# A change to a kernel

A Trainium2 kernel in raw Bass. Each change is traced through the code before it is run; then its result is given, and at the end why.

## The inputs

The reference program's inputs, by name, type and shape:

~~~text
x: float32 [8, 112, 256]
ctx_1024: float32 [8, 375, 256]
mask_BxS2_ik0: int32 [8, 375]
mask_BxS2_bk0: bool [8, 375]
mask_SxS2_bk1: bool [112, 375]
g_xattn: float32 [2]
g_ffn: float32 [2]
L0_xattn_w_q: float32 [256, 256]
L0_xattn_w_kv: float32 [256, 512]
L0_xattn_w_proj: float32 [256, 256]
L0_xattn_b_proj: float32 [256]
L0_xattn_g_x: float32 [256]
L0_xattn_b_x: float32 [256]
L0_xattn_g_kv: float32 [256]
L0_xattn_b_kv: float32 [256]
L0_ffn_clip_x: float32 [1]
L0_ffn_clip_down: float32 [1]
L0_ffn_w_gate: float32 [704, 256]
L0_ffn_w_up: float32 [704, 256]
L0_ffn_w_down: float32 [256, 704]
L1_xattn_Wq: float32 [256, 256]
L1_xattn_Wk: float32 [256, 256]
L1_xattn_Wv: float32 [256, 256]
L1_xattn_Wo: float32 [256, 256]
L1_xattn_bo: float32 [256]
L1_ffn_w_gate: float32 [704, 256]
L1_ffn_w_up: float32 [704, 256]
L1_ffn_w_down: float32 [256, 704]
~~~

## The kernel

This version passes the check below. Parts that the changes do not touch are left out, as marked.

~~~python
from contextlib import ExitStack
import concourse.bass as bass
from concourse import mybir
F32 = mybir.dt.float32
BF16 = mybir.dt.bfloat16
I32 = mybir.dt.int32
U32 = mybir.dt.uint32
U8 = mybir.dt.uint8
ALU = mybir.AluOpType
ACT = mybir.ActivationFunctionType
AX = mybir.AxisListType
NB, SQ, D = 8, 112, 256
SK, KC, KP = 375, 3, 125
H, HD = 16, 16
NF, FP, FC = 704, 768, 6
HALF = D // 128
GROUP = 4
NS = 3
STEPS = KC * (H // GROUP)
BLK = 16
WCOLS = FC * D
NBUF = 3
MW = -(-SK // 4)
EPS = 1e-5
QMAX = 127.0
SPLIT_TERMS = [(0, 0), (1, 0), (2, 0), (0, 1), (1, 1), (0, 2)]
ROWS_QK = HD * len(SPLIT_TERMS)
ROWS_S = ROWS_QK + 3
# ... lines 29 to 32 left out
ROUND_INT = 1.5 * 2.0 ** 23
ROUND_FP4 = 2.0 ** 22
WHALF = FC * D // 2
# ... lines 36 to 40 left out
BANK_OF = {"Q": (0,), "K": (1, 0), "V": (0, 1, 0), "X": (1, 1), "QX": (0,)}
A_BANK, OUT_BANK = 1, 2
class Batch:
    def __init__(self, i, c):
        self.i, self.c = i, c
        self.n = i * NBUF + c
        self.buf = c % NBUF
        self.turn = i + c // NBUF
        self.reused = not isinstance(i, int) or c >= NBUF
    def shift(self, k):
        return Batch(self.i, self.c + k)
class Fp4Tiles:
    def __init__(self, step, steps, take, parts, n):
        self.step, self.steps, self.n = step, steps, n
        self.src, self.norm, self.const, self.grid = (take(parts, [n]) for _ in range(4))
        self.scale, self.inv = (take(parts, [n // BLK]) for _ in range(2))
        self.wide = [parts, n // BLK, BLK]
    def blocks(self, tile):
# ... lines 59 to 79 left out
def build_program(nc, a, out):
    ctx = ExitStack()
    with ctx:
        def sb(name, shape, dt=F32):
            return ctx.enter_context(nc.sbuf_tensor(name, shape, dt))
        def sem(name):
            return ctx.enter_context(nc.semaphore(name))
        psum = ctx.enter_context(nc.psum_tensor("psum", [128, 8, 512], F32))
        banks = [psum[:, i, :] for i in range(8)]
# ... lines 89 to 95 left out
        ident = sb("ident", [128, 128])
        identb = sb("identb", [128, GROUP, 128], BF16)
        ones = sb("ones", [128, 128])
        graw = sb("graw", [128, 6])
        gates = sb("gates", [128, 6])
        ln_m = sb("ln_m", [SQ, NB + 1])
        ln_r = sb("ln_r", [SQ, NB + 1])
        x_stat = sb("x_stat", [SQ, NB, 6])
        ctx_m = sb("ctx_m", [KP, (NB + 1) * KC])
        ctx_r = sb("ctx_r", [KP, (NB + 1) * KC])
        lt = [sb(f"ln_tmp{i}", [128, NB * KC]) for i in range(4)]
        w_q = [sb(f"w_q{l}", [128, HALF, D]) for l in range(2)]
        w_k = [sb(f"w_k{l}", [128, HALF, D]) for l in range(2)]
        w_v = [sb(f"w_v{l}", [128, HALF, D]) for l in range(2)]
# ... lines 110 to 117 stand in the diff
        gm = sb("gm", [128, 16])
        w4 = [sb(f"w4_{n}", [128, WCOLS]) for n in range(3)]
        w4_const = sb("w4_const", [128, WHALF])
        w4_scale = sb("w4_scale", [128, WHALF // BLK])
        w4_inv = sb("w4_inv", [128, WHALF // BLK])
        w4_tiny = sb("w4_tiny", [1, 2])
        ARENA = 27400
        arena = sb("arena", [128, ARENA])
        at = [0]
        def take(parts, dims, dt=F32):
            n = 1
            for d in dims:
                n *= d
            size = {F32: 1, I32: 1, U32: 1, BF16: 2, U8: 4}[dt]
            words = -(-n // size)
            words += words % 2
            v = arena[0:parts, at[0]:at[0] + words]
            at[0] += words
            assert at[0] <= ARENA, at[0]
            v = (v if dt == F32 else v.bitcast(dt))[:, 0:n]
            if len(dims) > 1:
                names = "abcd"[:len(dims)]
                v = v.rearrange(f"p ({' '.join(names)}) -> p {' '.join(names)}",
# ... lines 141 to 146 stand in the diff
        k32 = take(128, [HALF, SK])
        kr = take(128, [HALF, SK])
        kparts = take(128, [3, HALF, SK], BF16)
# ... lines 150 to 155 stand in the diff
        pr = [take(KP, [GROUP * SQ]) for _ in range(3)]
# ... lines 157 to 176 stand in the diff
        m_one = take(1, [H * SK], BF16)
        m_int = take(NB + 2, [SK], I32)
        m_bytes = take(NB + 2, [MW], I32)
        m_keep = take(NB + 2, [SK])
        m_rows = take(NB + 2, [5, SK], BF16)
        mqk_bytes = take(SQ, [MW], I32)
        at[0] = 0
# ... lines 184 to 187 left out
        hT = take(128, [FC, NB * SQ])
        hr = take(128, [FC, NB * SQ])
        hq = take(128, [FC, NB * SQ], BF16)
        sil = [take(128, [NB * SQ // 2]) for _ in range(2)]
# ... lines 192 to 197 stand in the diff
        f_zq = take(SQ, [D])
        f_zT = take(128, [HALF, SQ])
        f_sil = take(SQ, [NF])
# ... lines 201 to 207 stand in the diff
        step = sem("vector_step")
        gexp_ready, var_ready, std_ready = sem("gexp_ready"), sem("var_ready"), sem("std_ready")
        w0_scaled, bias_mm, bias_ready = sem("w0_scaled"), sem("bias_mm"), sem("bias_ready")
# ... lines 211 to 217 stand in the diff
        for l in range(2):
            attn.append({n: sem(f"{n}_{l}") for n in (
                "ctx_normed", "xn_ready", "xT_mm", "xT_ready", "cT_mm", "cT0_ready", "cT1_ready", "k_mm",
# ... lines 221 to 225 left out
            for n in ("ctx_loaded", "rows_loaded"):
                attn[l][n] = [sem(f"{n}{i}_{l}") for i in range(NBUF)]
        g0 = {n: sem(f"ffn0_{n}") for n in ("col_ready", "colT_mm", "max_ready", "bc_mm", "zq_ready", "zT_mm",
                                            "zT0_ready", "zT1_ready", "gate_mm", "up_mm", "sil_ready", "h_ready", "hq_ready",
                                            "down_mm", "y_done", "diag_ready", "sd_mm")}
        g1 = {n: sem(f"ffn1_{n}") for n in ("pad_ready", "zstep", "zq_ready", "zT_mm", "zT_ready", "gate_mm", "up_mm", "sil_ready",
                                            "hstep", "habs_ready", "hqa_ready", "hqb_ready", "hT_mm", "hT_ready", "down_mm", "y_ready")}
        y_stored = sem("y_stored")
# ... lines 234 to 248 stand in the diff
                sp.dma_start(w4[n][:, :], a[f"ffn1_{n}"]).then_inc(ffn_w_loaded[1], 16)
            for n in range(2):
                sp.wait_ge(one_row, n + 1)
# ... lines 252 to 257 left out
            for l in range(2):
                s = attn[l]
                def load(b):
                    if b.reused and l == 0:
                        sp.wait_ge(s["k32_ready"], (b.n - 2) * HALF)
                    elif b.reused:
                        sp.wait_ge(s["v_mm"], (b.n - 2) * KC)
                    src = a["ctx_T" if l else "ctx_n"][bass.ds(b.n, 1)].rearrange("a p n -> p (a n)")
                    dst = craw[b.buf][:, 0:HALF * SK] if l else craw[b.buf][0:KP, :]
                    sp.dma_start(dst, src).then_inc(s["ctx_loaded"][b.buf], 16)
                    sp.dma_start(keepb[b.buf], keep_scr[l, bass.ds(b.n, 1), :].to_broadcast([128, SK])
                                 ).then_inc(s["ctx_loaded"][b.buf], 16)
                def spread(b):
# ... lines 271 to 283 left out
                    if l == 0:
                        sp.dma_start(kx[b.buf][ROWS_QK:ROWS_S], fill_scr[bass.ds(b.n, 1)].rearrange("a r n -> r a n")
                                     .to_broadcast([3, H, SK])).then_inc(s["rows_loaded"][b.buf], 16)
# ... lines 287 to 291 left out
                def iteration(b, behind, here, ahead, far):
                    if far:
                        load(b.shift(3))
                    if ahead:
                        spread(b.shift(1))
                    if here:
                        sp.wait_ge(s["nmT_ready"], b.n + 1)
# ... lines 299 to 317 stand in the diff
                    sp.wait_ge(s["ctx_loaded"][n % NBUF], (n // NBUF + 1) * 32)
            with sp.Fori(0, NB) as b:
                sp.wait_ge(g1["y_ready"], b + 1)
# ... lines 321 to 323 left out
        def _(pool):
            pool.memset(ident[:, :], 0.0).then_inc(ident_ready, 1)
            pool.memset(identb[:, :, :], 0.0).then_inc(ident_ready, 1)
# ... lines 327 to 334 left out
                    pool.wait_ge(one_stored, 16)
                pool.memset(m_one, value).then_inc(one_row, 1)
            for l in range(2):
# ... lines 338 to 344 stand in the diff
                    pool.wait_ge(g0["y_done"], NB)
                for i in range(NBUF):
                    pool.memset(vx[i][:, :, :, HD:], 1.0).then_inc(const_step, 1)
                pool.memset(nparts, 0.0).then_inc(ones_beside_v[l], 1)
                def split(b, whole, parts, rest, high, resid, mid, low, stored):
                    pool.wait_ge(s[high], b.n + 1)
                    pool.tensor_tensor(rest, whole, parts[:, 0], ALU.subtract).then_inc(s[resid], 1)
# ... lines 352 to 355 left out
                    pool.tensor_tensor(parts[:, 2], rest, parts[:, 1], ALU.subtract).then_inc(s[low], 1)
# ... lines 357 to 359 left out
                def iteration(b, behind, here, ahead, far):
# ... lines 361 to 365 left out
                    if quantise_weights:
                        w = w4[b.c - 1][:, bass.ds(b.i * WHALF, WHALF)]
                        blocks, wide = w.rearrange("p (r n) -> p r n", n=BLK), [128, WHALF // BLK, BLK]
                        pool.wait_ge(w4_scaled, b.n)
                        carry()
                        pool.tensor_tensor(blocks, blocks, w4_inv[:, :].unsqueeze(2).to_broadcast(wide), ALU.mult
                                           ).then_inc(w4_pool, 1)
                        pool.wait_ge(w4_const_ready, b.n)
                        pool.wait_ge(w4_pool, b.n * 3 - 2)
                        carry()
                        pool.tensor_tensor(w, w4_const[:, :], w, ALU.add).then_inc(w4_pool, 1)
                        pool.wait_ge(w4_pool, b.n * 3 - 1)
                        carry()
                        pool.tensor_tensor(w, w4_const[:, :], w, ALU.subtract).then_inc(w4_pool, 1)
                        pool.wait_ge(w4_pool, b.n * 3)
                        carry()
                        pool.tensor_tensor(blocks, blocks, w4_scale[:, :].unsqueeze(2).to_broadcast(wide), ALU.mult
                                           ).then_inc(w4_ready, 1)
# ... lines 384 to 391 left out
            def rescale_iteration(b, behind, here, ahead, far):
                if here:
# ... lines 394 to 396 left out
                    half = f_h.wide[1] // 2
# ... lines 398 to 402 left out
            pool.wait_ge(g1["pad_ready"], 1)
            rescale_z(0, True)
            rescale_z(1, False)
# ... lines 406 to 424 stand in the diff
                    bank = prep[BANK_OF.get(kind, (0,) * 4)[k]]
                    if kind == "QX":
                        act.wait_ge(s["xT_mm"], m.n + 1)
                        act.activation(xT, bank[:, 0:HALF * SQ].rearrange("p (f n) -> p f n", f=HALF), ACT.Copy
                                       ).then_inc(s["xT_ready"], 1)
                    elif kind == "X" and l == 0:
                        act.wait_ge(s["cT_mm"], m.n * 2 + k + 1)
                        act.activation(ctxT0[:, k, :], bank[:, 0:SK], ACT.Copy).then_inc(s[f"cT{k}_ready"], 1)
                    elif kind == "Q":
                        act.wait_ge(s["q_mm"], m.n + 1)
                        if m.reused or m.c:
                            act.wait_ge(s["ql_ready"], m.n)
                        for f in range(HALF):
# ... lines 438 to 443 stand in the diff
                    elif kind in ("kh", "qh"):
                        src, parts, name, halves = (k32, kparts, "k", HALF) if kind == "kh" else (q32, qparts, "q", HALF)
# ... lines 446 to 448 left out
                        act.activation(parts[:, 0], src, ACT.Copy).then_inc(s[name + "h_ready"], 1)
                    elif kind in ("km", "qm"):
                        src, parts, name = (kr, kparts, "k") if kind == "km" else (qr, qparts, "q")
                        act.wait_ge(s[name + "r_ready"], m.n + 1)
                        act.activation(parts[:, 1], src, ACT.Copy).then_inc(s[name + "m_ready"], 1)
                def iteration(b, behind, here, ahead, far):
                    t, m = b.shift(-1), b.shift(1)
                    for kind, k, stage in steps(behind, here, ahead, far):
                        if kind == "A":
# ... lines 458 to 460 left out
                            act.activation(nmT, s_bank[A_BANK][0:3 * H, :].bitcast(BF16)[:, 0:SQ], ACT.Copy).then_inc(s["nmT_ready"], 1)
                        elif kind == "T":
                            act.wait_ge(s["t_mm"], t.n * STEPS + k + 1)
                            act.activation(pr[k % 3], t_bank[k % 2][0:KP, 0:GROUP * SQ], ACT.Exp).then_inc(s["p_ready"], 1)
                        elif kind == "W" and k == 1 and l == 0:
                            act.wait_ge(w4_pool, b.n * 3 - 2)
                            act.wait_ge(ffn_w_loaded[1], 48)
# ... lines 468 to 474 stand in the diff
                    for kind, k, stage in steps(False, False, False, True):
# ... lines 476 to 484 stand in the diff
            act.activation(zT[:, 0, :], banks[0].bitcast(BF16)[:, 0:NB * SQ], ACT.Copy).then_inc(g0["zT0_ready"], 1)
            for n in range(2 * FC):
# ... lines 487 to 489 left out
                act.activation(sil[n % 2], banks[2 * (n % 3)][:, 0:NB * SQ // 2], ACT.Silu,
                               scale=s_w0[0][:, n // 2:n // 2 + 1]).then_inc(g0["sil_ready"], 1)
            act.wait_ge(var_ready, 5)
            act.activation(lt[3][0:SQ, 0:NB], lt[2][0:SQ, 0:NB], ACT.Sqrt).then_inc(std_ready, 1)
            attention(1)
            act.wait_ge(var_ready, 6)
            act.activation(lt[3][0:SQ, 0:NB], lt[2][0:SQ, 0:NB], ACT.Sqrt).then_inc(std_ready, 1)
# ... lines 497 to 520 left out
        def _(dve):
            count = [0]
            def chain(instruction):
                instruction.then_inc(step, 1)
                count[0] += 1
                dve.wait_ge(step, count[0])
            def moments(stat, parts, n, mean, var):
                m0, v0, m1, v1 = (stat[:, :, j] for j in (1, 2, 4, 5))
                d, q = lt[0][0:parts, 0:n], lt[1][0:parts, 0:n]
                dve.tensor_tensor(mean, m0, m1, ALU.add)
                dve.tensor_tensor(q, v0, v1, ALU.add)
                chain(dve.tensor_tensor(d, m0, m1, ALU.subtract))
                dve.tensor_scalar(mean, mean, 0.5, None, ALU.mult)
                dve.tensor_scalar(q, q, 1.0 / D, None, ALU.mult)
                chain(dve.tensor_tensor(d, d, d, ALU.mult))
                chain(dve.scalar_tensor_tensor(q, d, 0.25, q, ALU.mult, ALU.add))
                dve.tensor_scalar(var, q, EPS, None, ALU.add).then_inc(var_ready, 1)
# ... lines 538 to 541 left out
            dve.memset(ctx_r[:, NB * KC:(NB + 1) * KC], 0.0)
            dve.wait_ge(x_loaded, 16)
            for b in range(NB):
                last = dve.bn_stats(x_stat[:, b, :], x[:, b, :])
            chain(last)
            ve = lt[2][0:SQ, 0:NB]
# ... lines 548 to 570 stand in the diff
            dve.tensor_scalar(m_rows[:, 1, :], m_bytes.bitcast(U8)[:, 0:SK], 0.0, None, ALU.is_equal)
            for r in range(3):
# ... lines 573 to 611 stand in the diff
                    if kind == "K":
                        dve.wait_ge(s["k_mm"], m.n * HALF + k + 1)
                        if m.reused or m.c:
                            dve.wait_ge(s["kl_ready"], m.n)
                        dve.wait_ge(s["ctx_loaded"][m.buf], (m.turn + 1) * 32)
                        dve.scalar_tensor_tensor(k32[:, k, :], prep[BANK_OF[kind][k]][:, 0:SK], b_k[l][:, k:k + 1], keepb[m.buf],
                                                 ALU.add, ALU.mult).then_inc(s["k32_ready"], 1)
                def normalise(m, k):
                    if k == 0:
                        if m.reused or m.c:
                            dve.wait_ge(s["xT_mm"], m.n)
                        dve.tensor_scalar(xn, x[:, bass.ds(m.n, 1), :].rearrange("p a n -> p (a n)"),
                                          ln_m[:, bass.ds(m.n, 1)], ln_r[:, bass.ds(m.n, 1)],
                                          ALU.subtract, ALU.mult).then_inc(s["xn_ready"], 1)
                    elif l == 0:
                        c = k - 1
                        if c == 0:
                            dve.wait_ge(s["ctx_loaded"][m.buf], (m.turn + 1) * 32)
                        dve.tensor_scalar(craw[m.buf][0:KP, c * D:(c + 1) * D], craw[m.buf][0:KP, c * D:(c + 1) * D],
                                          ctx_m[:, bass.ds(m.n * KC + c, 1)], ctx_r[:, bass.ds(m.n * KC + c, 1)],
                                          ALU.subtract, ALU.mult).then_inc(s["ctx_normed"], 1)
                def iteration(b, behind, here, ahead, far):
                    t, m = b.shift(-1), b.shift(1)
                    for kind, k, stage in steps(behind, here, ahead, far):
                        if kind == "N":
                            normalise(b.shift(2), k)
                        elif kind == "W" and k == 0 and l == 0:
                            w = w4[b.c - 1][:, bass.ds(b.i * WHALF, WHALF)]
                            n0 = (b.n - 1) * 3
                            dve.wait_ge(w4_ready, b.n)
                            dve.wait_ge(ffn_w_loaded[1], 48)
                            dve.tensor_reduce(w4_scale[:, :], w.rearrange("p (r n) -> p r n", n=BLK), AX.X, ALU.max,
                                              apply_absolute_value=True).then_inc(w4_step, 1)
# ... lines 645 to 647 left out
                            dve.reciprocal(w4_inv[:, :], w4_scale[:, :]).then_inc(w4_step, 1)
# ... lines 649 to 654 left out
                        elif kind == "S":
                            dve.wait_ge(s["s_mm"], b.n * H + k + 1)
                            if l == 0:
                                dve.tensor_reduce(nmax[:, k:k + 1], s_bank[k % NS][0:SQ, 0:SK],
                                                  AX.X, ALU.max, negate=True).then_inc(s["nmax_ready"], 1)
                            else:
                                dve.memset(carrier[:, k % NS:k % NS + 1], 0.0)
# ... lines 662 to 667 stand in the diff
                                    dve.tensor_scalar(nmax, nmax, INF / 10, None, ALU.min).then_inc(s["nsplit"], 1)
                                else:
# ... lines 670 to 675 left out
                                dve.tensor_tensor(nres, nmax, nparts[:, 0:H], ALU.subtract).then_inc(s["nsplit"], 1)
                                dve.wait_ge(s["nsplit"], n0 + 3)
                                dve.tensor_copy(nparts[:, H:2 * H], nres).then_inc(s["nsplit"], 1)
# ... lines 679 to 684 stand in the diff
                            dve.wait_ge(s["norm_step"], t.n * 2 + 1)
                            dve.memset(gm[0:1, 15:16], 0.0)
# ... lines 687 to 690 left out
                        elif kind == "OUT":
                            dve.wait_ge(s["out_mm"], t.n + 1)
                            xt = x[:, bass.ds(t.n, 1), :].rearrange("p a n -> p (a n)")
                            dve.scalar_tensor_tensor(xt, s_bank[OUT_BANK][0:SQ, 0:D], gates[0:SQ, l:l + 1], xt,
# ... lines 695 to 701 stand in the diff
                    for k in range(1 + KC):
                        normalise(Batch(0, c), k)
# ... lines 704 to 711 stand in the diff
                for b in range(NB):
                    last = dve.bn_stats(x_stat[:, b, :], x[:, b, :])
                chain(last)
                moments(x_stat[:, :, :], SQ, NB, ln_m[:, 0:NB], ve)
                dve.wait_ge(std_ready, n_std)
                chain(dve.reciprocal(ln_r[:, 0:NB], lt[3][0:SQ, 0:NB]))
            def global_max(n, parts, scale_of, scale, inverse):
                dve.wait_ge(g0["colT_mm"], n + 1)
                dve.tensor_reduce(gm[0:1, 1:2], prep[1][0:1, 0:parts], AX.X, ALU.max).then_inc(g0["max_ready"], 1)
# ... lines 721 to 728 left out
            dve.tensor_reduce(gm[0:SQ, 0:1], z, AX.XY, ALU.max, apply_absolute_value=True).then_inc(g0["col_ready"], 1)
# ... lines 730 to 732 left out
            dve.tensor_scalar(zq, z, ROUND_INT, None, ALU.subtract).then_inc(g0["zq_ready"], 1)
# ... lines 734 to 738 left out
            dve.tensor_copy(gm[0:1, 13:14], gm[0:1, 2:3]).then_inc(g0["diag_ready"], 1)
            dve.wait_ge(g0["zT_mm"], 2)
            dve.tensor_copy(zT[:, 1, :], banks[1].bitcast(BF16)[:, 0:NB * SQ]).then_inc(g0["zT1_ready"], 1)
            NH = NB * SQ // 2
            for n in range(2 * FC):
                f, hf = divmod(n, 2)
# ... lines 745 to 752 left out
            dve.tensor_reduce(gm[:, 0:1], gm[:, 4:4 + FC], AX.X, ALU.max).then_inc(g0["col_ready"], 1)
# ... lines 754 to 757 left out
            for q in range(4):
                cols = slice(q * 2 * SQ, (q + 1) * 2 * SQ)
                chain(dve.tensor_scalar(hr[:, :, cols], hT[:, :, cols], gm[:, 11:12], QMAX, ALU.mult, ALU.min))
                chain(dve.tensor_scalar(hT[:, :, cols], hr[:, :, cols], -QMAX - 1.0, ROUND_INT, ALU.max, ALU.add))
                dve.tensor_scalar(hq[:, :, cols], hT[:, :, cols], ROUND_INT, None, ALU.subtract).then_inc(g0["hq_ready"], 1)
            for b in range(NB):
                dve.wait_ge(g0["down_mm"], b + 1)
                chain(dve.tensor_tensor(yt[b % 2], banks[b % 4][0:SQ, 0:D], sd_bc, ALU.mult))
                dve.tensor_tensor(x[:, b, :], x[:, b, :], yt[b % 2], ALU.add).then_inc(g0["y_done"], 1)
# ... lines 767 to 773 left out
            def quantise(chains, b, behind):
# ... lines 775 to 818 left out
                if chains[0][0] is f_h:
                    half = f_h.wide[1] // 2
# ... lines 821 to 826 left out
            def finish(m):
                dve.wait_ge(g1["down_mm"], m + 1)
                dve.scalar_tensor_tensor(f_o[:, bass.ds(m, 1), :].rearrange("p a n -> p (a n)"), banks[7][0:SQ, 0:D],
                                         gates[0:SQ, 3:4], tokens(m), ALU.mult, ALU.add).then_inc(g1["y_ready"], 1)
# ... lines 831 to 835 left out
            quantise([(f_z, 0)], 0, False)
            quantise([(f_z, 1)], 0, False)
# ... lines 838 to 844 stand in the diff
                        last = pe.matmul(banks[0][:, col * HALF + f:col * HALF + f + 1],
                                         w_raw[:, kk, lo + 128 * f:lo + 128 * f + 128], vecs[:, v, kk:kk + 1],
                                         start=kk == 0, stop=kk == HALF - 1)
            last.then_inc(bias_mm, 1)
            pe.wait_ge(bias_ready, 1)
            for kk in range(HALF):
# ... lines 851 to 865 stand in the diff
                    return craw[m.buf][:, 0:HALF * SK].rearrange("p (f n) -> p f n", f=HALF) if l else ctxT0
                def prep_step(kind, k, m):
                    bank = prep[BANK_OF.get(kind, (0,) * 4)[k]]
                    if kind == "QX":
                        pe.wait_ge(s["xn_ready"], m.n + 1)
                        if m.reused or m.c:
                            pe.wait_ge(s["v_ready"], m.n * KC)
# ... lines 873 to 875 left out
                    elif kind == "X" and l == 0:
                        if k == 0:
                            pe.wait_ge(s["ctx_normed"], m.n * KC + KC)
                            if m.reused or m.c:
                                pe.wait_ge(s["v_ready"], m.n * KC - 1)
# ... lines 881 to 892 left out
                    elif kind == "K":
# ... lines 894 to 897 left out
                        else:
                            pe.wait_ge(s["ctx_loaded"][m.buf], (m.turn + 1) * 32)
# ... lines 900 to 903 left out
                    elif kind == "V":
                        if k == 0:
                            pe.wait_ge(s["k32_ready"], (m.n + 1) * HALF)
                        elif k == 2:
                            pe.wait_ge(s["v_ready"], m.n * KC + 1)
# ... lines 909 to 912 left out
                def iteration(b, behind, here, ahead, far):
                    t, m = b.shift(-1), b.shift(1)
                    for kind, k, stage in steps(behind, here, ahead, far):
                        if kind == "A":
                            pe.wait_ge(s["nmax_split"], b.n + 1)
# ... lines 918 to 923 stand in the diff
                                pe.wait_ge(s["nmax_ready"], b.n * H + k + 1 - NS)
                            if k == A_BANK and (b.reused or b.c):
# ... lines 926 to 928 left out
                            rows = ROWS_QK if l else ROWS_S
                            dst = s_bank[k % NS][0:SQ, 0:SK]
# ... lines 931 to 946 left out
                        elif kind == "PV":
                            c, g = divmod(k, H // GROUP)
                            pe.wait_ge(s["p_ready"], t.n * STEPS + k + 1)
                            if k == 0:
                                pe.wait_ge(s["o_ready"], t.n + 1)
                                pe.wait_ge(s["v_ready"], (t.n + 1) * KC)
# ... lines 953 to 957 left out
                        elif kind == "OUT":
# ... lines 959 to 961 left out
                            for g in range(GROUP):
                                last = pe.matmul(s_bank[OUT_BANK][0:SQ, 0:D], oT[:, g, :], w_o[l][:, g, :], start=g == 0, stop=g == GROUP - 1)
# ... lines 964 to 973 stand in the diff
                    for kind, k, stage in steps(False, False, False, True):
                        prep_step(kind, k, Batch(0, c))
                pipeline(pe, iteration)
            def global_max(n, parts):
                pe.wait_ge(g0["col_ready"], n + 1)
                pe.transpose(prep[1][0:1, 0:parts], gm[0:parts, 0:1], ident[0:parts, 0:parts]).then_inc(g0["colT_mm"], 1)
                pe.wait_ge(g0["max_ready"], n + 1)
# ... lines 981 to 995 stand in the diff
                    last = pe.transpose(banks[kk].bitcast(BF16)[:, b * SQ:(b + 1) * SQ], zq[:, b, kk * 128:kk * 128 + 128],
                                        identb[0:SQ, 0, 0:SQ])
                last.then_inc(g0["zT_mm"], 1)
            pe.wait_ge(g0["diag_ready"], 1)
            for f in range(HALF):
                last = pe.matmul(banks[6][0:SQ, f * 128:f * 128 + 128], ones[:, 0:SQ], diag[:, f, :], start=True, stop=True)
# ... lines 1002 to 1005 left out
            for n in range(2 * FC):
                f, hf = divmod(n, 2)
# ... lines 1008 to 1015 left out
            for b in range(NB):
                pe.wait_ge(g0["hq_ready"], b // 2 + 1)
                if b >= 4:
                    pe.wait_ge(g0["y_done"], b - 3)
# ... lines 1020 to 1030 left out
            def ffn_iteration(b, behind, here, ahead, far):
# ... lines 1032 to 1052 left out
                if behind:
                    pe.wait_ge(g1["hT_ready"], 2 * b)
                    for f in range(FC):
                        last = pe.matmul(banks[7][0:SQ, 0:D], f_hT[:, f, :], wT1[2][:, f * D:(f + 1) * D], start=f == 0, stop=f == FC - 1)
# ... lines 1057 to 1074 stand in the diff
    from concourse.bass_utils import run_bass_kernel_spmd
    v = {k: np.asarray(t) for k, t in inputs.items()}
    def rows(w):
# ... lines 1078 to 1117 left out
~~~

## The check

Each version is built for the chip and then run in the instruction-level simulator with its race detector on. The run must end, and the outputs must be finite and agree with the reference within bounds. A version can fail by a data race, a semaphore race, a deadlock, NaN or inf, wrong values, a read of memory that it has not written, or a refusal by the build. The simulator fills memory that was never written with NaN and refuses most reads of bytes that still belong to an earlier tile.

## Change 1, to the kernel above

~~~diff
--- before.py
+++ after.py
@@ -110,8 +110,10 @@
         w_o = [sb(f"w_o{l}", [128, GROUP, D]) for l in range(2)]
         b_q = [sb(f"b_q{l}", [128, HALF]) for l in range(2)]
         b_k = [sb(f"b_k{l}", [128, HALF]) for l in range(2)]
-        wT0 = [sb(f"wT0_{n}", [128, WCOLS], BF16) for n in range(3)]
+        w8 = [sb(f"w8_{n}", [128, WCOLS], BF16) for n in range(3)]
         wT1 = [sb(f"wT1_{n}", [128, WCOLS]) for n in range(3)]
+        w8_max = sb("w8_max", [128, FC])
+        w8_inv = sb("w8_inv", [128, FC])
         s_w0 = [sb(f"s_w0_{n}", [128, FC]) for n in range(3)]
         maskqk = sb("maskqk", [SQ, SK], BF16)
         carrier = sb("carrier", [1, NS])
@@ -141,6 +143,7 @@
                                 **{k: d for k, d in zip(names[1:], dims[1:])})
             return v
         craw = [take(128, [KC * D]) for _ in range(NBUF)]
+        keepb = [take(128, [SK], BF16) for _ in range(NBUF)]
         xn = take(SQ, [D])
         ctxT0 = take(128, [HALF, SK])
         xT = take(128, [HALF, SQ])
@@ -150,6 +153,7 @@
         q32 = take(128, [HALF, SQ])
         qr = take(128, [HALF, SQ])
         qparts = take(128, [3, HALF, SQ], BF16)
+        PROLOGUE = at[0]
         kx = [take(128, [H, SK], BF16) for _ in range(NBUF)]
         qx = [take(128, [H, SQ], BF16) for _ in range(NBUF)]
         vx = [take(KP, [KC, H, 2 * HD]) for _ in range(NBUF)]
@@ -157,20 +161,14 @@
         rden = take(128, [GROUP * SQ])
         rdup = take(128, [GROUP * SQ])
         oT = take(128, [GROUP, SQ])
-        keepb = [take(128, [SK], BF16) for _ in range(NBUF)]
         nmax = take(SQ, [H])
         masked = [take(SQ, [SK], BF16) for _ in range(NS)]
         nres = take(SQ, [H])
         nparts = take(SQ, [128], BF16)
         nmT = take(3 * H, [SQ], BF16)
-        at[0] = 0
+        at[0] = PROLOGUE
         ctx_all = take(KP, [NB * KC, D])
         c_stat = take(KP, [NB * KC, 6])
-        wraw = [take(128, [WCOLS]) for n in range(3)]
-        wint = [take(128, [WCOLS], BF16) for n in range(3)]
-        wt = [take(128, [WCOLS]) for _ in range(2)]
-        wa = take(128, [FC * BLK])
-        wi = take(128, [FC * BLK])
         w_raw = take(128, [HALF, 4 * D])
         vecs = take(128, [4, HALF])
         bv_col = take(128, [HALF, 32])
@@ -192,6 +190,7 @@
         yt = [take(SQ, [D]) for _ in range(2)]
         sd_bc = take(SQ, [D])
         diag = take(128, [HALF, 128])
+        wT0 = [take(128, [WCOLS], BF16) for n in range(3)]
         at[0] = 0
         f_z = Fp4Tiles("zstep", Z_STEPS, take, SQ, D)
         f_h = Fp4Tiles("hstep", H_STEPS, take, SQ, NF)
@@ -201,7 +200,7 @@
         f_hq = take(SQ, [FP])
         f_hT = take(128, [FC, SQ])
         f_o = take(SQ, [NB, D])
-        x_loaded, ctx_loaded, small_loaded = sem("x_loaded"), sem("ctx_loaded"), sem("small_loaded")
+        x_loaded, ctx_loaded, small_loaded = sem("x_loaded"), [sem(f"ctx_loaded{i}") for i in range(2)], sem("small_loaded")
         masks_loaded, w1_loaded = sem("masks_loaded"), sem("w1_loaded")
         ffn_w_loaded = [sem(f"ffn_w_loaded{l}") for l in range(2)]
         ident_ready, mask_rows_ready, mask_rows_stored = sem("ident_ready"), sem("mask_rows_ready"), sem("mask_rows_stored")
@@ -211,7 +210,7 @@
         wq_ready, wT_mm, wT_ready = sem("wq_ready"), sem("wT_mm"), sem("wT_ready")
         one_row, one_stored, ones_beside_v = sem("one_row"), sem("one_stored"), [sem(f"ones_beside_v{l}") for l in range(2)]
         w4_step, w4_scaled, w4_abs, w4_const_ready = sem("w4_step"), sem("w4_scaled"), sem("w4_abs"), sem("w4_const_ready")
-        w4_pool, w4_ready, w4T_mm, w4T_ready = sem("w4_pool"), sem("w4_ready"), sem("w4T_mm"), sem("w4T_ready")
+        w4_pool, w4_ready = sem("w4_pool"), sem("w4_ready")
         prologue_done, const_rows = sem("prologue_done"), [sem(f"const_rows{l}") for l in range(2)]
         const_step = sem("const_step")
         attn = []
@@ -234,15 +233,18 @@
         block = ctx.enter_context(nc.Block())
         @block.sync
         def _(sp):
-            sp.dma_start(ctx_all.rearrange("p (b c) n -> p b (c n)", c=KC),
-                         a["ctx_n"][0:NB].rearrange("b p n -> p b n")).then_inc(ctx_loaded, 16)
             sp.dma_start(x[:, 0:NB, :], a["x"]).then_inc(x_loaded, 16)
-            for t, n in ((graw[:, :], "scal"), (vecs, "vecs"), (w_raw, "w_attn0"), (w_o[0][:, :, :], "w_o0")):
+            for t, n in ((graw[:, :], "scal"), (vecs, "vecs"), (w_raw, "w_attn0")):
                 sp.dma_start(t, a[n]).then_inc(small_loaded, 16)
             for t, n in ((m_int, "mask0"), (m_bytes, "mask1"), (mqk_bytes, "maskqk")):
                 sp.dma_start(t, a[n]).then_inc(masks_loaded, 16)
+            for half in range(2):
+                rows = slice(half * NB // 2, (half + 1) * NB // 2)
+                sp.dma_start(ctx_all.rearrange("p (b c) n -> p b (c n)", c=KC)[:, rows],
+                             a["ctx_n"][rows].rearrange("b p n -> p b n")).then_inc(ctx_loaded[half], 16)
+            sp.dma_start(w_o[0][:, :, :], a["w_o0"]).then_inc(small_loaded, 16)
             for n in range(3):
-                sp.dma_start(wraw[n], a[f"ffn0_{n}"]).then_inc(ffn_w_loaded[0], 16)
+                sp.dma_start(wT1[n][:, :], a[f"ffn0_{n}"]).then_inc(ffn_w_loaded[0], 16)
             for t, n in ((w_q[1], "w_q1"), (w_k[1], "w_k1"), (w_v[1], "w_v1"), (w_o[1], "w_o1")):
                 sp.dma_start(t[:, :, :], a[n]).then_inc(w1_loaded, 16)
             for n in range(3):
@@ -299,19 +301,19 @@
                         for part in range(3):
                             sp.dma_start(qx[b.buf][ROWS_S + part:ROWS_S + part + 1],
                                          nmT[part * H:(part + 1) * H, :]).then_inc(s["nmx_loaded"], 16)
+                if l:
+                    sp.wait_ge(g0["y_done"], NB)
+                load(Batch(0, 0))
+                load(Batch(0, 1))
+                load(Batch(0, 2))
                 if l == 0:
-                    sp.wait_ge(prologue_done, 2)
-                else:
-                    sp.wait_ge(g0["y_done"], NB)
+                    sp.wait_ge(prologue_done, 1)
                 for i in range(NBUF):
                     sp.dma_start(kx[i][ROWS_QK:ROWS_T], one_scr[0:1, :].rearrange("a (h n) -> a h n", h=H).to_broadcast(
                         [ROWS_T - ROWS_QK, H, SK])).then_inc(const_rows[l], 16)
                     sp.dma_start(qx[i][ROWS_QK:ROWS_T], one_scr[l:l + 1, 0:H * SQ].rearrange("a (h n) -> a h n", h=H).to_broadcast(
                         [ROWS_T - ROWS_QK, H, SQ])).then_inc(const_rows[l], 16)
                 sp.wait_ge(const_rows[l], 16 * 2 * NBUF)
-                load(Batch(0, 0))
-                load(Batch(0, 1))
-                load(Batch(0, 2))
                 spread(Batch(0, 0))
                 pipeline(sp, iteration)
                 for n in range(NB, NB + 2):
@@ -338,7 +340,7 @@
                 s = attn[l]
                 if l == 0:
                     pool.memset(w4_tiny[:, :], 0.0).then_inc(w4_ready, 1)
-                    pool.wait_ge(prologue_done, 2)
+                    pool.wait_ge(prologue_done, 1)
                     pool.wait_ge(mask_rows_stored, 32)
                     pool.wait_ge(one_stored, 32)
                 else:
@@ -406,19 +408,18 @@
             tiles_pipeline(pool, rescale_iteration)
         @block.scalar
         def _(act):
-            act.wait_ge(small_loaded, 64)
+            act.wait_ge(small_loaded, 48)
             act.activation(gates[:, 0:4], graw[:, 0:4], ACT.Tanh).then_inc(gexp_ready, 1)
             act.activation(gates[:, 4:6], graw[:, 4:6], ACT.Exp, scale=-1.0).then_inc(gexp_ready, 1)
-            for n, (dst, src) in enumerate(((lt[3][0:SQ, 0:NB], lt[2][0:SQ, 0:NB]), (lt[3][0:KP, :], lt[2][0:KP, :]),
-                                            (lt[3][0:SQ, 0:NB], lt[2][0:SQ, 0:NB]))):
+            for kk in range(HALF):
+                for w, v, lo in ((w_q, 0, 0), (w_k, 2, D), (w_v, 2, 2 * D)):
+                    act.activation(w[0][:, kk, :], w_raw[:, kk, lo:lo + D], ACT.Copy, scale=vecs[:, v, kk:kk + 1]
+                                   ).then_inc(w0_scaled, 1)
+            for n, (dst, src) in enumerate(((lt[3][0:SQ, 0:NB], lt[2][0:SQ, 0:NB]), (lt[3][0:SQ, 0:NB], lt[2][0:SQ, 0:NB]),
+                                            (lt[3][0:KP, :], lt[2][0:KP, :]))):
                 act.wait_ge(var_ready, n + 1)
                 act.activation(dst, src, ACT.Sqrt).then_inc(std_ready, 1)
-            for n, (m, lo, cols, src) in enumerate(weight_units(0)):
-                act.wait_ge(wT_mm, n + 1)
-                bank = banks[n % 8]
-                act.activation(wT0[m][:, lo:lo + cols], bank.bitcast(BF16)[:, 0:cols], ACT.Copy).then_inc(wT_ready, 1)
-            act.wait_ge(wT_ready, len(list(weight_units(0))))
-            act.activation(gm[0:1, 15:16], graw[0:1, 0:1], ACT.Copy).then_inc(prologue_done, 1)
+            act.wait_ge(bias_ready, 1)
             def attention(l):
                 s = attn[l]
                 def prep_step(kind, k, m):
@@ -438,6 +439,8 @@
                             act.activation(q32[:, f, :], bank[:, f * SQ:(f + 1) * SQ], ACT.Identity, bias=b_q[l][:, f:f + 1],
                                            scale=float(HD) ** -0.5).then_inc(s["q32_ready"], 1)
                     elif kind == "V":
+                        if k == 0 and m.c == 0:
+                            act.wait_ge(ones_beside_v[l], 1)
                         act.wait_ge(s["v_mm"], m.n * KC + k + 1)
                         act.activation(vx[m.buf][:, k, :, 0:HD],
                                        bank[0:KP, 0:D].rearrange("p (h d) -> p h d", h=H), ACT.Copy).then_inc(s["v_ready"], 1)
@@ -468,7 +471,6 @@
                             act.activation(w4_const[:, :], w4[b.c - 1][:, bass.ds(b.i * WHALF, WHALF)], ACT.Abs).then_inc(w4_abs, 1)
                         elif stage in ("ahead", "far"):
                             prep_step(kind, k, m if stage == "ahead" else b.shift(2))
-                act.wait_ge(ones_beside_v[l], 1)
                 for c in range(2):
                     for kind, k, stage in steps(False, False, c == 1, False):
                         prep_step(kind, k, Batch(0, 0))
@@ -476,9 +478,12 @@
                         prep_step(kind, k, Batch(0, c))
                 pipeline(act, iteration)
             attention(0)
-            for n, (m, lo, cols, src) in enumerate(weight_units(1)):
-                act.wait_ge(w4T_mm, n + 1)
-                act.activation(wT1[m][:, lo:lo + cols], banks[n % 7][:, 0:cols], ACT.Copy).then_inc(w4T_ready, 1)
+            for n, (layer, m, lo, cols, src) in enumerate(weight_units()):
+                act.wait_ge(wT_mm, n + 1)
+                if layer == 0:
+                    act.activation(wT0[m][:, lo:lo + cols], banks[n % 7].bitcast(BF16)[:, 0:cols], ACT.Copy).then_inc(wT_ready, 1)
+                else:
+                    act.activation(wT1[m][:, lo:lo + cols], banks[n % 7][:, 0:cols], ACT.Copy).then_inc(wT_ready, 1)
             act.wait_ge(var_ready, 4)
             act.activation(lt[3][0:SQ, 0:NB], lt[2][0:SQ, 0:NB], ACT.Sqrt).then_inc(std_ready, 1)
             act.wait_ge(g0["zT_mm"], 1)
@@ -548,23 +553,10 @@
             moments(x_stat[:, :, :], SQ, NB, ln_m[:, 0:NB], ve)
             dve.wait_ge(std_ready, 1)
             chain(dve.reciprocal(ln_r[:, 0:NB], lt[3][0:SQ, 0:NB]))
-            dve.wait_ge(ctx_loaded, 16)
-            for n in range(NB * KC):
-                last = dve.bn_stats(c_stat[:, n, :], ctx_all[:, n, :])
-            chain(last)
-            moments(c_stat, KP, NB * KC, ctx_m[:, 0:NB * KC], lt[2][0:KP, :])
-            dve.wait_ge(std_ready, 2)
-            chain(dve.reciprocal(ctx_r[:, 0:NB * KC], lt[3][0:KP, :]))
             v2 = lt[0][0:SQ, 0:NB]
             chain(dve.tensor_tensor(lt[1][0:SQ, 0:NB], ln_r[:, 0:NB], ln_r[:, 0:NB], ALU.mult))
             chain(dve.tensor_scalar(v2, lt[1][0:SQ, 0:NB], -EPS, 1.0, ALU.mult, ALU.add))
             dve.tensor_scalar(ve, v2, EPS, None, ALU.add).then_inc(var_ready, 1)
-            dve.wait_ge(gexp_ready, 2)
-            chain(dve.tensor_scalar(gates[:, 4:6], gates[:, 4:6], 1.0, None, ALU.add))
-            chain(dve.reciprocal(gates[:, 4:6], gates[:, 4:6]))
-            dve.wait_ge(std_ready, 3)
-            chain(dve.reciprocal(lt[1][0:SQ, 0:NB], lt[3][0:SQ, 0:NB]))
-            chain(dve.tensor_tensor(ln_r[:, 0:NB], ln_r[:, 0:NB], lt[1][0:SQ, 0:NB], ALU.mult))
             dve.wait_ge(masks_loaded, 48)
             chain(dve.tensor_scalar(m_keep, m_int, 0.0, None, ALU.not_equal))
             dve.tensor_copy(m_rows[:, 0, :], m_keep)
@@ -573,39 +565,48 @@
                 last = dve.tensor_scalar(m_rows[:, 2 + r, :], m_keep, 1.0, FILL_PARTS[r], ALU.subtract, ALU.mult)
             last.then_inc(mask_rows_ready, 1)
             dve.tensor_scalar(maskqk[:, :], mqk_bytes.bitcast(U8)[:, 0:SK], 0.0, -INF, ALU.not_equal, ALU.mult)
-            dve.wait_ge(small_loaded, 64)
+            dve.wait_ge(gexp_ready, 2)
+            chain(dve.tensor_scalar(gates[:, 4:6], gates[:, 4:6], 1.0, None, ALU.add))
+            chain(dve.reciprocal(gates[:, 4:6], gates[:, 4:6]))
+            dve.wait_ge(std_ready, 2)
+            chain(dve.reciprocal(lt[1][0:SQ, 0:NB], lt[3][0:SQ, 0:NB]))
+            chain(dve.tensor_tensor(ln_r[:, 0:NB], ln_r[:, 0:NB], lt[1][0:SQ, 0:NB], ALU.mult))
             dve.memset(bv_col, 0.0)
             for l in range(2):
                 dve.memset(b_q[l][:, :], 0.0)
-                dve.memset(b_k[l][:, :], 0.0)
-            for kk in range(HALF):
-                dve.tensor_scalar(w_q[0][:, kk, :], w_raw[:, kk, 0:D], vecs[:, 0, kk:kk + 1], None, ALU.mult)
-                dve.tensor_scalar(w_k[0][:, kk, :], w_raw[:, kk, D:2 * D], vecs[:, 2, kk:kk + 1], None, ALU.mult)
-                chain(dve.tensor_scalar(w_v[0][:, kk, :], w_raw[:, kk, 2 * D:3 * D], vecs[:, 2, kk:kk + 1], None, ALU.mult))
+                chain(dve.memset(b_k[l][:, :], 0.0))
             dve.wait_ge(bias_mm, 1)
             dve.tensor_scalar(b_q[0][:, :], banks[0][:, 0:HALF], float(HD) ** -0.5, None, ALU.mult)
             dve.tensor_copy(b_k[0][:, :], banks[0][:, HALF:2 * HALF])
             dve.tensor_copy(bv_col[:, :, HD], banks[0][:, 2 * HALF:3 * HALF]).then_inc(bias_ready, 1)
+            for n in range(NB * KC):
+                if n % (NB * KC // 2) == 0:
+                    dve.wait_ge(ctx_loaded[n // (NB * KC // 2)], 16)
+                last = dve.bn_stats(c_stat[:, n, :], ctx_all[:, n, :])
+            chain(last)
+            moments(c_stat, KP, NB * KC, ctx_m[:, 0:NB * KC], lt[2][0:KP, :])
+            dve.wait_ge(small_loaded, 64)
             dve.wait_ge(bias_mm, 2)
             chain(dve.tensor_tensor(w_o[0][0:32, 0, :], w_o[0][0:32, 0, :], banks[1][0:32, 0:D], ALU.add))
-            dve.wait_ge(ffn_w_loaded[0], 48)
-            for n in range(3):
+            dve.wait_ge(std_ready, 3)
+            chain(dve.reciprocal(ctx_r[:, 0:NB * KC], lt[3][0:KP, :]))
+            dve.wait_ge(w0_scaled, 2 * 3)
+            dve.tensor_copy(gm[0:1, 13:14], graw[0:1, 0:1]).then_inc(prologue_done, 1)
+            def quantise_int8(n):
                 rows = HALF if n == 2 else FC
-                w3 = wraw[n].rearrange("p (r n) -> p r n", r=rows)
+                if n == 0:
+                    dve.wait_ge(ffn_w_loaded[0], 48)
+                w = wT1[n][:, :]
+                w3 = w.rearrange("p (r n) -> p r n", r=rows)
                 sc = s_w0[n][:, 0:rows]
-                chain(dve.tensor_reduce(wa[:, 0:rows], w3, AX.X, ALU.max, apply_absolute_value=True))
-                chain(dve.tensor_scalar(sc, wa[:, 0:rows], 1.0 / QMAX, 1e-30, ALU.mult, ALU.max))
-                chain(dve.reciprocal(wi[:, 0:rows], sc))
-                t3 = wt[0].rearrange("p (r n) -> p r n", r=rows)
-                if n:
-                    dve.wait_ge(wq_ready, n)
+                chain(dve.tensor_reduce(w8_max[:, 0:rows], w3, AX.X, ALU.max, apply_absolute_value=True))
+                chain(dve.tensor_scalar(sc, w8_max[:, 0:rows], 1.0 / QMAX, 1e-30, ALU.mult, ALU.max))
+                chain(dve.reciprocal(w8_inv[:, 0:rows], sc))
                 for r in range(rows):
-                    last = dve.tensor_scalar(t3[:, r, :], w3[:, r, :], wi[:, r:r + 1], QMAX, ALU.mult, ALU.min)
+                    last = dve.tensor_scalar(w3[:, r, :], w3[:, r, :], w8_inv[:, r:r + 1], QMAX, ALU.mult, ALU.min)
                 chain(last)
-                chain(dve.tensor_scalar(wt[1], wt[0], -QMAX - 1.0, ROUND_INT, ALU.max, ALU.add))
-                dve.tensor_scalar(wint[n], wt[1], ROUND_INT, None, ALU.subtract).then_inc(wq_ready, 1)
-            dve.wait_ge(wq_ready, 3)
-            dve.tensor_copy(gm[0:1, 14:15], graw[0:1, 0:1]).then_inc(prologue_done, 1)
+                chain(dve.tensor_scalar(w, w, -QMAX - 1.0, ROUND_INT, ALU.max, ALU.add))
+                dve.tensor_scalar(w8[n][:, :], w, ROUND_INT, None, ALU.subtract).then_inc(wq_ready, 1)
             def attention(l):
                 s = attn[l]
                 def prep_step(kind, k, m):
@@ -662,6 +663,8 @@
                                 dve.tensor_tensor_reduce(masked[k % NS], s_bank[k % NS][0:SQ, 0:SK], maskqk[:, :], 1.0, -2 * INF,
                                                          ALU.add, ALU.max, accum_out=nmax[:, k:k + 1]).then_inc(s["nmax_ready"], 1)
                             if k == H - 1:
+                                if b.c == 0:
+                                    dve.wait_ge(ones_beside_v[l], 1)
                                 n0 = b.n * 4
                                 dve.wait_ge(s["nmax_ready"], (b.n + 1) * H)
                                 if l == 0:
@@ -679,6 +682,8 @@
                                 dve.wait_ge(s["nsplit"], n0 + 4)
                                 dve.tensor_tensor(nparts[:, 2 * H:3 * H], nres, nparts[:, H:2 * H], ALU.subtract
                                                   ).then_inc(s["nmax_split"], 1)
+                                if b.c == 0 and l == 0:
+                                    quantise_int8(2)
                         elif kind == "PV" and k == STEPS - 1:
                             dve.wait_ge(s["pv_mm"], (t.n + 1) * STEPS)
                             dve.reciprocal(rden, pv_bank[:, 0:GROUP * SQ]).then_inc(s["norm_step"], 1)
@@ -695,7 +700,6 @@
                                                      ALU.mult, ALU.add).then_inc(s["x_done"], 1)
                         elif stage in ("ahead", "far"):
                             prep_step(kind, k, m if stage == "ahead" else b.shift(2))
-                dve.wait_ge(ones_beside_v[l], 1)
                 dve.memset(gm[0:1, 15:16], 0.0).then_inc(s["o_ready"], 1)
                 dve.memset(gm[0:1, 14:15], 0.0).then_inc(s["x_done"], 1)
                 for c in range(2):
@@ -704,8 +708,12 @@
                 for c in range(2):
                     for kind, k, stage in steps(False, False, c == 1, False):
                         prep_step(kind, k, Batch(0, 0))
+                    if c == 1 and l == 0:
+                        quantise_int8(0)
                     for kind, k, stage in steps(False, False, False, True):
                         prep_step(kind, k, Batch(0, c))
+                if l == 0:
+                    quantise_int8(1)
                 pipeline(dve, iteration)
             def token_norms(done, count, n_std):
                 dve.wait_ge(done, count)
@@ -838,7 +846,7 @@
             tiles_pipeline(dve, ffn_iteration)
         @block.tensor
         def _(pe):
-            pe.wait_ge(small_loaded, 64)
+            pe.wait_ge(small_loaded, 48)
             for col, (lo, v) in enumerate(((0, 1), (D, 3), (2 * D, 3))):
                 for f in range(HALF):
                     for kk in range(HALF):
@@ -851,15 +859,6 @@
                 last = pe.matmul(banks[1][0:32, 0:D], bv_col[:, kk, :], w_raw[:, kk, 3 * D:4 * D], start=kk == 0, stop=kk == HALF - 1)
             last.then_inc(bias_mm, 1)
             pe.wait_ge(ident_ready, 5)
-            for n, (m, lo, cols, blocks) in enumerate(weight_units(0)):
-                pe.wait_ge(wq_ready, m + 1)
-                if n >= 8:
-                    pe.wait_ge(wT_ready, n - 7)
-                bank = banks[n % 8]
-                for j, c in enumerate(blocks):
-                    last = pe.transpose(bank.bitcast(BF16)[:, 128 * j:128 * j + 128], wint[m][:, c:c + 128], identb[:, 0, :])
-                last.then_inc(wT_mm, 1)
-            pe.wait_ge(wT_ready, len(list(weight_units(0))))
             def attention(l):
                 s = attn[l]
                 def ctxT(m):
@@ -918,6 +917,8 @@
                             pe.transpose(s_bank[A_BANK].bitcast(BF16)[:, 0:SQ], nparts,
                                          identb[0:SQ, 0, 0:SQ]).then_inc(s["nmT_mm"], 1)
                         elif kind == "S":
+                            if k == 0 and b.c == 0:
+                                pe.wait_ge(const_rows[l], 16 * 2 * NBUF)
                             if k == 0:
                                 pe.wait_ge(s["rows_loaded"][b.buf], (b.turn + 1) * 16 * (2 * len(SPLIT_TERMS) + (l == 0)))
                             if k >= NS or b.reused or b.c:
@@ -964,10 +965,10 @@
                             last.then_inc(s["out_mm"], 1)
                         elif stage in ("ahead", "far"):
                             prep_step(kind, k, m if stage == "ahead" else b.shift(2))
-                pe.wait_ge(ones_beside_v[l], 1)
-                pe.wait_ge(const_rows[l], 16 * 2 * NBUF)
                 if l:
                     pe.wait_ge(w1_loaded, 64)
+                else:
+                    pe.wait_ge(w0_scaled, 2 * 3)
                 for c in range(2):
                     for kind, k, stage in steps(False, False, c == 1, False):
                         prep_step(kind, k, Batch(0, 0))
@@ -981,15 +982,19 @@
                 pe.matmul(prep[1][:, 1:2], ones[0:1, :], gm[0:1, 1:2], start=True, stop=True).then_inc(g0["bc_mm"], 1)
             attention(0)
             pe.wait_ge(attn[0]["x_done"], NB + 1)
+            pe.wait_ge(wq_ready, 3)
             pe.wait_ge(w4_ready, 7)
-            for n, (m, lo, cols, blocks) in enumerate(weight_units(1)):
+            for n, (layer, m, lo, cols, blocks) in enumerate(weight_units()):
                 if n >= 7:
-                    pe.wait_ge(w4T_ready, n - 6)
+                    pe.wait_ge(wT_ready, n - 6)
                 for j, c in enumerate(blocks):
-                    last = pe.transpose(banks[n % 7][:, 128 * j:128 * j + 128], w4[m][:, c:c + 128], ident[:, :])
-                last.then_inc(w4T_mm, 1)
+                    if layer == 0:
+                        last = pe.transpose(banks[n % 7].bitcast(BF16)[:, 128 * j:128 * j + 128], w8[m][:, c:c + 128], identb[:, 0, :])
+                    else:
+                        last = pe.transpose(banks[n % 7][:, 128 * j:128 * j + 128], w4[m][:, c:c + 128], ident[:, :])
+                last.then_inc(wT_mm, 1)
             global_max(0, SQ)
-            pe.wait_ge(w4T_ready, len(list(weight_units(1))))
+            pe.wait_ge(wT_ready, len(list(weight_units())))
             pe.wait_ge(g0["zq_ready"], 1)
             for kk in range(HALF):
                 for b in range(NB):
@@ -1057,18 +1062,19 @@
                     last.then_inc(g1["down_mm"], 1)
             transpose_z(0)
             tiles_pipeline(pe, ffn_iteration)
-def weight_units(l):
-    for m in range(3):
-        per = 6 if l == 0 else 3 if m < 2 else 4
-        blocks = []
-        if m < 2:
-            for kk in range(HALF):
-                blocks += [f * D + kk * 128 for f in range(FC)]
-        else:
-            for f in range(FC):
-                blocks += [hf * FP + f * 128 for hf in range(HALF)]
-        for u in range(0, len(blocks), per):
-            yield m, u * 128, per * 128, blocks[u:u + per]
+def weight_units():
+    for l in range(2):
+        for m in range(3):
+            per = 6 if l == 0 else 3 if m < 2 else 4
+            blocks = []
+            if m < 2:
+                for kk in range(HALF):
+                    blocks += [f * D + kk * 128 for f in range(FC)]
+            else:
+                for f in range(FC):
+                    blocks += [hf * FP + f * 128 for hf in range(HALF)]
+            for u in range(0, len(blocks), per):
+                yield l, m, u * 128, per * 128, blocks[u:u + per]
 def kernel(**inputs):
     import numpy as np
     import concourse.bacc as bacc
~~~

### Trace

1. The hunks, in order.
 - Allocation: `wT0` leaves fixed SBUF; `w8`, `w8_max`, `w8_inv` join it.
 - Arena: `keepb` moves below a new mark `PROLOGUE`; the prologue tiles start there; `wraw`, `wint`, `wt`, `wa`, `wi` go; `wT0` joins the ffn0 layout.
 - Semaphores: `ctx_loaded` becomes two; `w4T_mm`, `w4T_ready` go.
 - SP: the context load is halved, `w_o0` is issued later, ffn0 weights land in `wT1`; `load` moves before the `prologue_done` wait.
 - Pool: `prologue_done` 1.
 - ACT: `small_loaded` 48, scaling of `w_raw`, reordered Sqrts, a moved `ones_beside_v` wait, merged evacuations.
 - DVE: reordered prologue, `quantise_int8` inside attention, a moved wait.
 - PE: `small_loaded` 48, moved waits, merged transposes.
 - `weight_units()` covers both layers.

2. Space. Fixed SBUF: `w8` has the shape and dtype of the old `wT0`, so the new data is 2 * 6 * 4 = 48 bytes. Arena words up to the mark: 2304 + 564 + 256 + 750 + 224 + 750 + 750 + 1126 + 224 + 224 + 336 = 7508. Then kx 9000, qx 2688, vx 4608, pr 1344, rden/rdup/oT 1344, nmax 16, masked 564, nres 16, nparts 64, nmT 56: 27208, under 27400. The prologue set ends near 20,800. In the ffn0 layout, `wT0` adds 3 * 768 = 2304 words; the left-out lines hold some tiles, but the printed ones come to about 15,400, and `take` asserts the limit.

3. Does an early `load` or prep step hit a prologue tile? `craw`, `keepb`, `xn`, `ctxT0`, `xT`, `k32`, `kparts`, `q32`, `qparts` all lie below 7508, and `ctx_all` starts there. `load` also reads `keep_scr`; its store and wait are in left-out SP lines ahead of it. kx, qx and vx lie above the mark. SP writes kx and qx after `prologue_done` 1, and Pool waits for it, `mask_rows_stored` 32 and `one_stored` 32 before the vx memset.

4. Does `prologue_done` 1 cover every reader of the prologue region? The increment by DVE comes after `bias_mm` 2 (PE finished with `w_raw` and `bv_col`), `w0_scaled` 6 (ACT finished with `w_raw` and `vecs`: 2 * 3 activations) and chained bn_stats. The counts agree.

5. The moved `ones_beside_v` waits. ACT waits at V with `k == 0 and m.c == 0`, which is Batch(0,0) in the prelude; PE reaches vx through `v_ready`, so it is covered. DVE waits before writing `nparts`, at k = 15 of batch 0. The `W` indexing `w4[b.c - 1]` shows the looped batches have c = 1 to 3, so c = 0 is the peeled batch. PE waits `const_rows` before its first S. These close.

6. `quantise_int8`. Order on DVE: 0 in the prelude, 1 before `pipeline`, 2 in batch 0; the wait `ffn_w_loaded[0]` 48 precedes call 0 and is the full count of three loads. `chain` uses a Python count, so it must not run inside the Fori; c = 0 is peeled. In place, `w` is read and written at the same elements, which the overlap warning for the 2-port modes does not reach. `wq_ready` reaches 3, which PE awaits before any transpose, so ACT overwrites `wT1` only after DVE has read it.

7. Merged transposes. Layer 0 uses 6 * 128 bf16 = 1536 bytes of a bank; layer 1 uses 3 or 4 blocks of fp32, at most 2048. Unit 7 waits `wT_ready` 1 before reusing bank 0; the last units follow the same count. `wT0` lies over attention tiles, but PE has passed `x_done` NB + 1 and its own PV reads; ACT writes after `wT_mm`. Attention 1 refills the region after `y_done` NB.

8. The Sqrt order. `var_ready` 1 is x, 2 is `ve` for v2, 3 the context moments. ACT writes `lt[3]` in that order; DVE awaits `std_ready` 2 and chains its reciprocal before the third moments. The matching holds. `banks[1]` is read by DVE before `xn_ready`, so PE's S steps cannot overwrite it early.

9. The load waits. SP issues `for t, n in ((graw[:, :], "scal"), (vecs, "vecs"), (w_raw, "w_attn0"))`, each `.then_inc(small_loaded, 16)`: 48 in all. Then come three mask loads and two context halves on other semaphores, then `sp.dma_start(w_o[0][:, :, :], a["w_o0"]).then_inc(small_loaded, 16)`: 64. No SP wait stands between these starts. ACT and PE wait `small_loaded` 48 and read `graw`, `vecs` and `w_raw`.

10. Can 48 be met without the first three? The Trainium skill (DMA: Bandwidth & Descriptors) says each engine that takes part in a DMA posts its own +1, that an HWDGE issuer posts the remaining 16 − k at once, that completion is not FIFO per issuing engine, and that two in-flight DMAs sharing a semaphore let a wait pass early. With `w_raw` at 12 of 16, scal and vecs complete, and 4 increments of `w_o0`, the value is 16 + 16 + 12 + 4 = 48. Then `w_raw` is partly unwritten while ACT scales it and PE multiplies it.

11. Does anything else order `w_o0` after those consumers or after `w_raw`? The starts between them carry no waits, and sharing SP's queue does not make these loads complete, or their increments of `small_loaded` land, in order. The passing code waited for 64 everywhere, the full total, so it had no such wait. The context halves got one semaphore each, `ctx_loaded[half]`; `small_loaded` did not. DVE's wait for 64 remains complete, but it does not hold ACT or PE. The suspicion stands.

12. Weighing. Space, aliasing, bank reuse and the moved waits close on printed lines. The 48 waits on ACT and PE can be met by different increments, and this follows from the program on every schedule; they are the first waits of those engines. The possible early read of `w_raw` or `vecs` is the consequence. The forecast is a semaphore race reported on `small_loaded`.

Verdict before the run: it fails with a semaphore race (chance of passing: 15 in 100).

### Result

The version failed with a semaphore race.

~~~text
SemaphoreRace: Activation (I-892) waits for semaphore $103 small_loaded >= 48, which can be met by SP (I-53) (incremented it to 16), SP (I-54) (incremented it to 32), SP (I-55) (incremented it to 48) and also by SP (I-54) (incremented it to 32), SP (I-55) (incremented it to 48), SP (I-61) (incremented it to 64): on hardware the wait may pass after either.
~~~

## Trying a fix

Steps 9 to 11 found it. `Activation (I-892)` is ACT's `small_loaded` 48 wait; SP I-53, I-54 and I-55 load `scal`, `vecs` and `w_attn0`, and I-61 loads `w_o0`. PE's 48 wait has the same slip. A separate semaphore for `w_o0` cures both without stalling SP.

~~~diff
--- before.py
+++ after.py
@@ -202,5 +202,5 @@
         f_o = take(SQ, [NB, D])
         x_loaded, ctx_loaded, small_loaded = sem("x_loaded"), [sem(f"ctx_loaded{i}") for i in range(2)], sem("small_loaded")
-        masks_loaded, w1_loaded = sem("masks_loaded"), sem("w1_loaded")
+        masks_loaded, w1_loaded, w_o0_loaded = sem("masks_loaded"), sem("w1_loaded"), sem("w_o0_loaded")
         ffn_w_loaded = [sem(f"ffn_w_loaded{l}") for l in range(2)]
         ident_ready, mask_rows_ready, mask_rows_stored = sem("ident_ready"), sem("mask_rows_ready"), sem("mask_rows_stored")
@@ -243,5 +243,5 @@
                 sp.dma_start(ctx_all.rearrange("p (b c) n -> p b (c n)", c=KC)[:, rows],
                              a["ctx_n"][rows].rearrange("b p n -> p b n")).then_inc(ctx_loaded[half], 16)
-            sp.dma_start(w_o[0][:, :, :], a["w_o0"]).then_inc(small_loaded, 16)
+            sp.dma_start(w_o[0][:, :, :], a["w_o0"]).then_inc(w_o0_loaded, 16)
             for n in range(3):
                 sp.dma_start(wT1[n][:, :], a[f"ffn0_{n}"]).then_inc(ffn_w_loaded[0], 16)
@@ -586,5 +586,5 @@
             chain(last)
             moments(c_stat, KP, NB * KC, ctx_m[:, 0:NB * KC], lt[2][0:KP, :])
-            dve.wait_ge(small_loaded, 64)
+            dve.wait_ge(w_o0_loaded, 16)
             dve.wait_ge(bias_mm, 2)
             chain(dve.tensor_tensor(w_o[0][0:32, 0, :], w_o[0][0:32, 0, :], banks[1][0:32, 0:D], ALU.add))
~~~

With three loads left on `small_loaded`, 48 is its full total, and DVE waits for the full 16 of `w_o0` before adding to `w_o[0]`. The semaphore count returns to that before the change. A left-out wait for 64 would now deadlock, but none is likely. The larger risk is a second fault in the reordered prologue, the in-place quantisation or the moved waits, which this early report may have hidden. Chance of passing: 77 in 100.

The patched version passed the check.

The run confirms that the patch cures the fault: 48 is now the full total of `small_loaded`, and DVE alone waits for `w_o0`. It adds no wait and gives up no part of the change. The forecast guessed that no left-out line waits for 64; the run ended, which bears that out for the check. No second fault showed; the patched version was not run on a chip. The printed lines show no other place to mend.

## Why change 1 failed

The rule is in the message, and the Trainium skill's DMA page supports it: completion is not FIFO per issuing engine, and two DMAs in flight on one semaphore can fill each other's count.

In the passing kernel every printed wait on `small_loaded` was for 64, the full total, which only all four loads can meet.

A chip could be harmed too: ACT or PE could read `graw`, `vecs` or `w_raw` before all of it has landed (not run).

The trace in hindsight. The forecast was right. Steps 9 to 11 decided it, and they hold.

Step 12 holds in what it says of the 48 waits on ACT and PE. It goes too far where it says that space and aliasing "close on printed lines": step 2 left the ffn0 layout to the `take` assert, with tiles not printed, and step 3 rested on left-out SP lines for `keep_scr`. The patched version changes neither and passes, which settles both for the check.

To carry over. When a wait on a semaphore shared by several DMA loads is for less than their total, check whether a load that it does not count can be in flight before the wait has passed and before the counted loads have completed, and so fill the count.
